# A change to a kernel

A Trainium2 kernel in Tile. Each change is traced through the code before it is run; then its result is given, and at the end why.

## The inputs

From the reference program:

~~~python
kernel_name = 'mk_xattn_ffn_d2_seqx_r4_1d46a8'
~~~

The reference program's inputs, by name, type and shape:

~~~text
x: float32 [2, 1024, 256]
ctx_1024: float32 [2, 77, 256]
fside_1x1xSxS2_0: float32 [1, 1, 1024, 77]
mask_BxSxS2_if1: int32 [2, 1024, 77]
L0_xattn_Wq: float32 [256, 256]
L0_xattn_Wk: float32 [256, 256]
L0_xattn_Wv: float32 [256, 256]
L0_xattn_Wo: float32 [256, 256]
L0_ffn_router_w: float32 [32, 256]
L0_ffn_router_bias: float32 [32]
L0_ffn_gate_w: float32 [32, 128, 256]
L0_ffn_up_w: float32 [32, 128, 256]
L0_ffn_down_w: float32 [32, 256, 128]
L0_ffn_sgate_w: float32 [512, 256]
L0_ffn_sup_w: float32 [512, 256]
L0_ffn_sdown_w: float32 [256, 512]
L1_xattn_Wq: float32 [256, 256]
L1_xattn_bq: float32 [256]
L1_xattn_Wk: float32 [256, 256]
L1_xattn_bk: float32 [256]
L1_xattn_Wv: float32 [256, 256]
L1_xattn_bv: float32 [256]
L1_xattn_Wo: float32 [256, 256]
L1_xattn_bo: float32 [256]
L1_ffn_gate_w: float32 [8, 256]
L1_ffn_gate_b: float32 [8]
L1_ffn_expert_bias: float32 [8]
L1_ffn_w1: float32 [8, 256, 1024]
L1_ffn_b1: float32 [8, 1024]
L1_ffn_w2: float32 [8, 1024, 256]
L1_ffn_b2: float32 [8, 256]
~~~

## The kernel

This version passes the check below. Parts that the changes do not touch are left out, as marked.

~~~python
from contextlib import ExitStack
import concourse.bass as bass
import concourse.bass_isa as bass_isa
import concourse.tile as tile
from concourse import mybir
from concourse.masks import make_identity
from concourse._compat import with_exitstack
F32 = mybir.dt.float32
I32 = mybir.dt.int32
BF16 = mybir.dt.bfloat16
F16 = mybir.dt.float16
AF = mybir.ActivationFunctionType
ALU = mybir.AluOpType
AX = mybir.AxisListType
PSUM = bass.MemoryType.PSUM
P = 128
D = 256
KC = D // P
B = 2
S = 1024
N = B * S
NT = N // P
TPB = S // P
NB = N // 512
H = 16
DH = D // H
HG = 8
NG = H // HG
SK = 77
RW = HG * SK
NV = (RW + P - 1) // P
# ... lines 32 to 35 left out
NP = H // 2
KR = 3 * 2 * DH
VW = DH + 1
VSEG = [(0, 3, 0), (1, 3, 3 * VW), (3, 3, 6 * VW), (4, 3, 9 * VW), (6, 2, 12 * VW)]
VC = 14 * VW
RUNS = [(0, 4), (4, 4), (8, 4), (12, 4)]
NSD = 1
BT = 2
EPS = 1e-5
@with_exitstack
def tile_xattn_ffn(ctx: ExitStack, tc: tile.TileContext, t_in, out):
    nc = tc.nc
    const = ctx.enter_context(tc.tile_pool(name="const", bufs=1))
    small = ctx.enter_context(tc.tile_pool(name="small", bufs=4))
    dram = ctx.enter_context(tc.tile_pool(name="dram", bufs=1, space=bass.MemoryType.DRAM))
    hd = dram.tile([N, D + E0], F32, tag="hd", name="hd")
    hx = dram.tile([N, 2 * D], F32, tag="hx", name="hx")
    yd = dram.tile([NS0 * P, D], F32, tag="yd", name="yd")
    x = const.tile([P, NT, D], F32, tag="x", name="x")
    ctxT = const.tile([P, KC, B, SK], F32, tag="ctx", name="ctx")
    def load_x(t0, t1):
        nc.sync.dma_start(x[:, t0:t1, :], t_in["x"][:, t0:t1, :])
    ident = const.tile([P, P], F32, tag="ident", name="ident")
    make_identity(nc, ident)
    ident_b = const.tile([P, P], BF16, tag="ident_b", name="ident_b")
    nc.vector.tensor_copy(ident_b, ident)
    vmask = const.tile([P, NV, HG], F32, tag="vmask", name="vmask")
# ... lines 63 to 71 left out
    def counter(shape, pattern, base, mult, dt, nm):
        ii = small.tile(shape, I32, tag="cnt_" + nm, name=nm + "i", bufs=1)
        nc.gpsimd.iota(ii, pattern=pattern, base=base, channel_multiplier=mult)
        f = const.tile(shape, dt, tag=nm, name=nm)
        nc.vector.tensor_copy(f, ii)
        return f
# ... lines 78 to 82 left out
    tokx = const.tile([P, NT, TOPK], F16, tag="tokx", name="tokx")
    nc.vector.tensor_copy(tokx, tok1[:, :, None].to_broadcast([P, NT, TOPK]))
    iota_e = const.tile([P, P, 16], F16, tag="iota_e", name="iota_e")
    nc.gpsimd.tensor_copy(iota_e, iota_f[:, :, None].to_broadcast([P, P, 16]))
    ones_b = const.tile([P, 512], BF16, tag="ones_b", name="ones_b")
    nc.gpsimd.memset(ones_b, 1.0)
    ustr = const.tile([P, P], BF16, tag="ustr", name="ustr")
# ... lines 90 to 93 left out
    uu = const.tile([P, 2, E0], BF16, tag="uu", name="uu")
# ... lines 95 to 100 left out
    hp = small.tile([P, 1], I32, tag="hp", name="hp", bufs=1)
    nc.gpsimd.iota(hp, pattern=[[0, 1]], base=0, channel_multiplier=1)
    nc.vector.tensor_scalar(hp, hp, 4, 1, ALU.arith_shift_right, ALU.bitwise_and)
    pmask = const.tile([P, 2], F32, tag="pmask", name="pmask")
    nc.vector.tensor_copy(pmask[:, 1:2], hp)
    nc.vector.tensor_scalar(pmask[:, 0:1], pmask[:, 1:2], -1.0, 1.0, ALU.mult, ALU.add)
    nhalf = const.tile([P, 8], F32, tag="nhalf", name="nhalf")
    nc.gpsimd.memset(nhalf, -0.5)
    selk = const.tile([P, 4, 2, KR], F16, tag="selk", name="selk")
# ... lines 110 to 114 left out
    selv = const.tile([SK, NV, P], F16, tag="selv", name="selv")
# ... lines 116 to 121 left out
    vm = const.tile([P, B * NG, VC // VW], F32, tag="vm", name="vm")
# ... lines 123 to 127 left out
    def load(shape, src, nm):
        d = const.tile(shape, F32, tag=nm, name=nm)
        nc.sync.dma_start(d, src)
        return d
    def ln_begin(t0, nt):
        d = dict(t0=t0, nt=nt)
        for nm, sh in (("st", [P, nt, 6]), ("mv", [P, nt, 2]), ("v", [P, nt]), ("r0", [P, nt]), ("q", [P, nt])):
            d[nm] = small.tile(sh, F32, tag=f"ln{nm}{nt}", name="ln" + nm)
        return d
    def ln_stats(d, i):
        nc.vector.bn_stats(d["st"][:, i, :], x[:, d["t0"] + i, :])
    def ln_aggr(d):
        for i in range(d["nt"]):
            nc.vector.bn_aggr(d["mv"][:, i, :], d["st"][:, i, :])
    def ln_var(d):
        nc.vector.tensor_scalar(d["v"], d["mv"][:, :, 1], EPS, None, ALU.add)
    def ln_root(d):
        nc.gpsimd.tensor_tensor(d["r0"], d["v"], nhalf[:, : d["nt"]], ALU.pow)
    def ln_newton(d, i):
        r0, q = d["r0"], d["q"]
        if i == 0:
            nc.vector.tensor_tensor(q, r0, r0, ALU.mult)
        elif i == 1:
            nc.vector.tensor_tensor(q, q, d["v"], ALU.mult)
        elif i == 2:
            nc.vector.tensor_scalar(q, q, -0.5, 1.5, ALU.mult, ALU.add)
        else:
            nc.vector.tensor_tensor(q, r0, q, ALU.mult)
    def ln_shift(d):
        nc.vector.scalar_tensor_tensor(d["r0"], d["mv"][:, :, 0], -1.0, d["q"], ALU.mult, ALU.mult)
    def ln_apply(d, i, dst):
        nc.scalar.activation(
            dst, x[:, d["t0"] + i, :], AF.Identity,
            bias=d["r0"][:, i : i + 1], scale=d["q"][:, i : i + 1],
        )
    def rows_of(dst, t0, nt):
        return dst[t0 * P : (t0 + nt) * P, :].rearrange("(i p) d -> p i d", p=P)
    def pow2(bound, pool, nm, least):
        n = bound.shape[1]
        b = pool.tile([P, n], F32, tag=nm + "b", name=nm + "b")
        nc.vector.tensor_scalar(b, bound, least, None, ALU.max)
        e = pool.tile([P, n], I32, tag=nm + "e", name=nm + "e")
        nc.vector.tensor_scalar(e, b.bitcast(I32), 0x7F800000, None, ALU.bitwise_and)
        s = pool.tile([P, 2, n], F32, tag=nm + "s", name=nm + "s")
        nc.vector.tensor_scalar(
            s[:, 0, :].bitcast(I32), e, -1.0, float((127 + 127 + 14) << 23), ALU.mult, ALU.add
        )
        nc.vector.tensor_scalar(s[:, 1, :].bitcast(I32), e, -float(14 << 23), None, ALU.add)
        return s[:, 0, :], s[:, 1, :]
    def greatest(src, rows, pool, nm, n=1):
        m = pool.tile([P, 2, n], F32, tag=nm + "m", name=nm + "m")
        if rows < P:
            nc.vector.memset(m[:, 0, :], 0.0)
        nc.vector.tensor_reduce(
            m[:rows, 0, :], src, AX.XY if len(src.shape) == 3 and n == 1 else AX.X, ALU.max,
            apply_absolute_value=True,
        )
        nc.gpsimd.partition_all_reduce(m[:, 1, :], m[:, 0, :], P, bass_isa.ReduceOp.absmax)
        return m[:, 1, :]
    def three_rows(vec, pool, nm):
        v = pool.tile([3, D], F32, tag="tr_v", name=nm + "v")
        nc.sync.dma_start(v, vec.partition_broadcast(3))
        parts = []
        for i in range(3):
            p = pool.tile([3, D], BF16, tag=f"tr_p{i}", name=f"{nm}p{i}")
# ... lines 193 to 196 left out
        r = const.tile([P, D], BF16, tag=nm, name=nm)
# ... lines 198 to 203 left out
    def attn_prep(l, ap, wk, ps, tag, w, maski=None):
        o = {"wq": w[:, 0], "wo": w[:, 3]}
        pk = ps.tile([P, NG, B * SK], F32, tag=tag, name="pk")
# ... lines 207 to 215 left out
        else:
            kT = wk.tile([P, NG, B * SK], F32, tag="kT", name="kT", bufs=1)
# ... lines 218 to 222 left out
        qs = ap.tile([P, 1], F32, tag="qbs", name="qbs")
        if l == 1:
            bb = greatest(bq, P, ap, "bb")
            nc.vector.scalar_tensor_tensor(qs, qb, 256.0, bb, ALU.mult, ALU.add)
        else:
            nc.vector.tensor_scalar(qs, qb, 256.0, None, ALU.mult)
        o["sq"], iq = pow2(qs, ap, "sq", 2.0 ** -15)
        sk, ik = pow2(kb, ap, "sk", 2.0 ** -15)
        k16 = wk.tile([P, 2, NG, B * SK], F16, tag="k16", name="k16", bufs=1)
        nc.scalar.activation(k16[:, 0], kT, AF.Copy, scale=sk)
        nc.vector.scalar_tensor_tensor(k16[:, 1], kT, sk, k16[:, 0], ALU.mult, ALU.subtract)
        beta = ap.tile([P, 1], F32, tag="beta", name="beta")
# ... lines 235 to 237 left out
        KS = ap.tile([KR, NP, 2, B * SK], F16, tag="KS", name=f"KS{l}")
        o["KS"] = KS
        for j0 in range(0, NP, 3):
            n = min(3, NP - j0)
            pr = ps.tile([KR, 3, B * SK], F32, tag=tag, name="pr")
# ... lines 243 to 254 left out
        pv = ps.tile([SK, B, D], F32, tag=tag, name="pv")
# ... lines 256 to 262 left out
        else:
            v = wk.tile([SK, B, D], F32, tag="v", name="v", bufs=1)
# ... lines 265 to 268 left out
        v16 = wk.tile([SK, 2, B * D], F16, tag="v16", name="v16", bufs=1)
# ... lines 270 to 274 left out
        VB = ap.tile([P, 2, B * NG, VC], F16, tag="VB", name=f"VB{l}")
# ... lines 276 to 281 left out
        for hl in range(2):
            for b in range(B):
                pr = ps.tile([P, NG, nseg, DH], F32, tag=tag, name="pr")
# ... lines 285 to 296 left out
        if l == 1:
            o["mask"] = ap.tile([P, NT, SK], BF16, tag="negm", name="negm")
            nc.vector.tensor_scalar(o["mask"], maski, 0.0, -(2.0 ** 100), ALU.is_equal, ALU.mult)
            yield o
    def attention(l, op, sli, pools, hook, add_y=None):
        work, ps_mm, ps_sc, ps_o, ps_r = pools
        if True:
            qd = dram.tile([2, D, N], F16, tag=f"qd{l}", name=f"qd{l}")
            BW = BT * P
            blocks = [dict() for _ in range(NT // BT)]
            def q_gather(m, j):
                for i in range(2):
                    t, k = BT * m + (2 * j + i) % BT, (2 * j + i) // BT
                    nc.gpsimd.indirect_dma_start(
                        x[:, t, :], None, yd,
                        bass.IndirectOffsetOnAxis(ap=sli[:, t, k : k + 1], axis=0),
                        compute_op=ALU.add,
                    )
            def q_stats(i):
                def go(m):
                    if i == 0:
                        blocks[m]["ln"] = ln_begin(BT * m, BT)
                    if l == 1:
                        add_y(BT * m + i)
                    ln_stats(blocks[m]["ln"], i)
                return go
            def q_aggr(m):
                ln_aggr(blocks[m]["ln"])
            def q_var(m):
                ln_var(blocks[m]["ln"])
            def q_root(m):
                ln_root(blocks[m]["ln"])
            def q_newton(i):
                return lambda m: ln_newton(blocks[m]["ln"], i)
            def q_shift(m):
                ln_shift(blocks[m]["ln"])
            def q_apply(i):
                def go(m):
                    d = blocks[m]["ln"]
                    if i == 0:
                        d["h"] = work.tile([P, BT, D], F32, tag="lnh", name="lnh", bufs=2)
                    ln_apply(d, i, d["h"][:, i, :])
                return go
            def q_turn(m):
                hT = work.tile([P, BT, KC, P], F32, tag="hT", name="hT", bufs=2)
                pt = ps_mm.tile([P, BT, KC, P], F32, tag="mm", name="pt")
                h = blocks[m]["ln"]["h"]
                for i in range(BT):
                    for kc in range(KC):
                        nc.tensor.transpose(pt[:, i, kc, :], h[:, i, kc * P : (kc + 1) * P], ident)
                nc.scalar.copy(hT, pt)
                blocks[m]["hT"] = hT
            def q_proj(g):
                def go(m):
                    if g == 0:
                        blocks[m]["pq"] = ps_mm.tile([P, NG, BW], F32, tag="mm", name="pq")
                    pq = blocks[m]["pq"]
                    for kc in range(KC):
                        nc.tensor.matmul(
                            pq[:, g, :].rearrange("p (i c) -> p i c", i=BT),
                            op["wq"][:, kc, g * P : (g + 1) * P],
                            blocks[m]["hT"][:, :, kc, :],
                            start=(kc == 0), stop=(kc == KC - 1 and l == 0),
                        )
                    if l == 1:
# ... lines 362 to 366 left out
            def q_hi(m):
                q16 = work.tile([P, 2, NG, BW], F16, tag="q16", name="q16", bufs=2)
                nc.scalar.activation(q16[:, 0], blocks[m]["pq"], AF.Copy, scale=op["sq"])
                blocks[m]["q16"] = q16
            def q_lo(m):
                q16 = blocks[m]["q16"]
                nc.vector.scalar_tensor_tensor(
                    q16[:, 1], blocks[m]["pq"], op["sq"], q16[:, 0], ALU.mult, ALU.subtract
                )
            def q_lay(m):
                c = slice(m * BW, (m + 1) * BW)
                for hl in range(2):
                    nc.sync.dma_start(
                        qd[hl, :, c].rearrange("(g p) c -> p g c", p=P), blocks[m]["q16"][:, hl]
                    )
            def q_take(m):
                c = slice(m * BW, (m + 1) * BW)
                q = work.tile([KR, NP, BW], F16, tag="QS", name="QS", bufs=2)
                for i, hl in enumerate((0, 0, 1)):
                    nc.sync.dma_start(
                        q[32 * i : 32 * i + 32], qd[hl, :, c].rearrange("(j r) c -> r j c", r=32)
                    )
                blocks[m] = dict(QS=q)
# ... lines 390 to 392 left out
            def scores(u):
                t, g = units[u]
                KS = op["KS"]
                sc = ps_sc.tile([P, HG, P], F32, tag="sc", name="sc")
                q = blocks[t // BT]["QS"]
                c = slice((t % BT) * P, (t % BT + 1) * P)
                for i in range(2):
                    for j in range(2):
                        pr = 4 * g + 2 * i + j
                        nc.tensor.matmul(
                            sc[:, 2 * (2 * i + j) : 2 * (2 * i + j) + 2, :SK], q[:, pr, c],
                            KS[:, pr].rearrange("p i (b k) -> p i b k", b=B)[:, :, t // TPB, :],
                            start=(j == 0), stop=(j == 1 and l == 0),
                        )
                    if l == 1:
# ... lines 408 to 413 left out
            def bias_or_max(u):
                t, g = units[u]
                sck = st[u]["sc"][:, :, :SK]
                a = work.tile([P, HG, SK], F32, tag="a", name="a", bufs=5)
                mx = small.tile([P, HG], F32, tag="mx", name="mx")
                st[u].update(a=a, mx=mx)
                if l == 0:
# ... lines 421 to 423 left out
                    )
                else:
                    nc.vector.tensor_reduce(mx, sck, AX.X, ALU.max)
            def shift(u):
                sc, a, mx = st[u].pop("sc"), st[u]["a"], st[u].pop("mx")
                mxb = mx[:, :, None].to_broadcast([P, HG, SK])
                if l == 0:
                    nc.vector.tensor_reduce(mx, a, AX.X, ALU.max)
                    nc.gpsimd.tensor_tensor(a, a, mxb, ALU.subtract)
                else:
                    nc.vector.tensor_tensor(a, sc[:, :, :SK], mxb, ALU.subtract)
            def exps(u):
                a = st[u]["a"]
                nc.scalar.activation(a, a, AF.Exp, scale=1.0 if l == 0 else op["beta"])
            def weights(u):
                p16 = work.tile([P, 2, NV * P], F16, tag="p16", name="p16")
                nc.vector.memset(p16[:, :, RW:], 0.0)
                st[u]["p16"] = p16
            def high(u):
                nc.scalar.copy(st[u]["p16"][:, 0, :RW], st[u]["a"].rearrange("p h k -> p (h k)"))
            def turn(u):
                a, p16 = st[u].pop("a"), st[u].pop("p16")
                eng = nc.gpsimd
                eng.tensor_tensor(
                    p16[:, 1, :RW], a.rearrange("p h k -> p (h k)"), p16[:, 0, :RW], ALU.subtract
                )
                pT = work.tile([P, 2 * NV, P], F16, tag="pT", name="pT", bufs=5)
                nc.sync.dma_start_transpose(pT, p16.rearrange("p a c -> p (a c)"))
                st[u]["pT"] = pT
            def values(u):
                t, g = units[u]
                q = (t // TPB) * NG + g
                VB = op["VB"]
                pT = st[u].pop("pT")
                po = ps_o.tile([P, HG, VW], F32, tag="po", name="po")
                pf = po.rearrange("p h d -> p (h d)")
                order = [(j, 0, 0) for j in (0, 2, 4, 1, 3)]
                order += [(j, a, b) for j in range(NV) for a, b in ((0, 1), (1, 0))]
                for n, (j, a, b) in enumerate(order):
                    r = min(P, RW - j * P)
                    h0, nh, c0 = VSEG[j]
                    nc.tensor.matmul(
                        pf[:, h0 * VW : (h0 + nh) * VW], pT[:r, a * NV + j, :],
                        VB[:r, b, q, c0 : c0 + nh * VW],
                        start=(n == 0), stop=(n == len(order) - 1),
                    )
                st[u]["po"] = po
            outs = {}
            def recip(u):
                st[u]["rs"] = small.tile([P, HG], F32, tag="rs", name="rs")
                nc.vector.reciprocal(st[u]["rs"], st[u]["po"][:, :, DH])
            def norm(u):
                t, g = units[u]
                s = st.pop(u)
                if g == 0:
                    outs[t] = work.tile([P, D], F32, tag="oN", name="oN")
                nc.vector.tensor_tensor(
                    outs[t][:, g * P : (g + 1) * P].rearrange("p (h d) -> p h d", d=DH),
                    s["po"][:, :, :DH], s["rs"][:, :, None].to_broadcast([P, HG, DH]), ALU.mult,
                )
            def out_turn(t):
                o = outs.pop(t)
                pt = ps_mm.tile([P, KC, P], F32, tag="mm", name="pt")
                for kc in range(KC):
                    nc.tensor.transpose(pt[:, kc, :], o[:, kc * P : (kc + 1) * P], ident)
                oT = work.tile([P, KC, P], F32, tag="oT", name="oT")
                nc.scalar.copy(oT, pt)
                outs[t] = oT
            def out_proj(t):
                oT = outs.pop(t)
                pw = ps_mm.tile([P, D], F32, tag="mm", name="pw")
                for kc in range(KC):
                    nc.tensor.matmul(
                        pw, oT[:, kc, :], op["wo"][:, kc, :],
                        start=(kc == 0), stop=False,
                    )
                if l == 1:
                    nc.tensor.matmul(pw, ones_b[:, :P], op["bo3"], start=False, stop=False)
                nc.tensor.matmul(pw, ident, x[:, t, :], start=False, stop=True)
                outs[t] = pw
            def out_add(t):
                nc.scalar.copy(x[:, t, :], outs.pop(t))
            stages = [
                (0, "A", q_stats(0)), (0, "B", q_stats(1)), (1, "A", q_aggr), (1, "B", q_var),
                (1, "R", q_root), (2, "A", q_newton(0)), (2, "B", q_newton(1)),
                (2, "C", q_newton(2)), (3, "A", q_newton(3)), (3, "B", q_shift), (3, "E", q_apply(0)),
                (3, "E", q_apply(1)), (4, "T", q_turn), (5, "T", q_proj(0)), (5, "T", q_proj(1)),
                (5, "E", q_hi), (6, "A", q_lo), (6, "S", q_lay),
                (7, "S", q_take),
            ]
            lead = 9
            if l == 0:
                stages = [
                    (0, "A", q_stats(0)), (0, "B", q_stats(1)), (1, "A", q_aggr), (1, "B", q_var),
                    (2, "P", q_root), (2, "B", q_newton(0)), (2, "C", q_newton(1)),
                    (3, "A", q_newton(2)), (3, "B", q_newton(3)), (4, "A", q_shift), (4, "E", q_apply(0)),
                    (4, "E", q_apply(1)), (5, "T", q_turn), (6, "T", q_proj(0)), (6, "T", q_proj(1)),
                    (7, "E", q_hi), (8, "A", q_lo), (8, "S", q_lay),
                    (9, "S", q_take),
                ]
                lead = 12
            lag = 5
            per = BT * NG
            ahead = 2 * BT + 1
            first = -lead - (2 if l == 1 else 0)
            def at(i, fn, count=nu):
                if 0 <= i < count:
                    fn(i)
            def at_tile(i, fn):
                if i % 2 == 0:
                    at(i // 2, fn, NT)
            for i in range(first, nu + lag + 6):
                hook(i, 0)
                def extras(place):
                    for m in range(len(blocks)):
                        for after, where, fn in stages:
                            if where == place and after == i - (per * m - lead):
                                fn(m)
                at(i + 1, scores)
                at(i - lag, values)
                at_tile(i - lag - 2, out_turn)
                at_tile(i - lag - 3, out_proj)
                extras("T")
                extras("P")
                at(i - 2, turn)
                at(i, bias_or_max)
                extras("A")
                hook(i, 1)
                at(i, shift)
                at(i - lag, recip)
                extras("B")
                extras("R")
                extras("C")
                at(i - 1, weights)
                at(i - lag, norm)
                at(i - 1, exps)
                extras("E")
                at(i - 1, high)
                at_tile(i - lag - 3, out_add)
                hook(i, 2)
                extras("S")
                if l == 1:
                    if i == first:
                        for j in range(2 * BT):
                            q_gather(0, j)
                    for m in range(1, len(blocks)):
                        j = i - (per * m - lead - ahead)
                        if 0 <= j < 2 * BT:
                            q_gather(m, j)
    def rank(k, g, t0, nt, work, ps):
        ne, kk, mask = k["ne"], k["kk"], k["mask"]
        mk = mask[:, t0 : t0 + nt, :]
        R = ps.tile([P, nt, ne], F32, tag="mm", name="R")
        mms = [(0, ustr, mk)]
        for t in range(nt - 1):
            mms.append((
                t + 1, ones_b[:, :P],
                mask[:, t0 + t : t0 + t + 1, :].to_broadcast([P, nt - 1 - t, ne]),
            ))
        for q in range(g):
            mms.append((0, ones_b[:, :P], k["msum"][:, q, None, :].to_broadcast([P, nt, ne])))
        for n, (t, a, b) in enumerate(mms):
            nc.tensor.matmul(R[:, t:, :], a, b, start=(n == 0), stop=(n == len(mms) - 1))
        with nc.allow_low_precision(reason="integers up to 16"):
            nc.vector.tensor_reduce(
                k["msum"][:, g, :], mk.rearrange("p t e -> p e t"), AX.X, ALU.add
            )
        yield
        Vm = k["Vm"][:, t0 : t0 + nt, :]
        nc.vector.scalar_tensor_tensor(Vm, R, 1.0, mk, ALU.add, ALU.mult)
        m = work.tile([P, nt, 8], F32, tag=f"mr{ne}", name="mr", bufs=1)
        if kk > 1:
            V = work.tile([P, nt, ne], F32, tag=f"Vr{ne}", name="Vr", bufs=1)
            nc.vector.tensor_tensor(V, mk, ebase[:, None, :].to_broadcast([P, nt, ne]), ALU.mult)
            nc.vector.tensor_tensor(V, V, Vm, ALU.add)
            for t in range(nt):
                nc.vector.max(m[:, t, :], V[:, t, :])
        else:
            nc.vector.tensor_reduce(m[:, :, 0:1], Vm, AX.X, ALU.add)
        yield
        pi = work.tile([P, nt, kk], I32, tag=f"pi{ne}", name="pi", bufs=1)
        nc.vector.tensor_scalar(pi, m[:, :, :kk], -1.0, None, ALU.add)
        nc.vector.tensor_scalar(pi, pi, P - 1, None, ALU.bitwise_and)
        pf = work.tile([P, nt * kk], F16, tag=f"pf{ne}", name="pf", bufs=1)
        nc.vector.tensor_copy(pf, pi.rearrange("p t k -> p (t k)"))
        yield
        oa = k["oa"][g]
        sh = [P, P, nt * kk]
        nc.vector.tensor_tensor(
            oa, iota_e[:, :, : nt * kk], pf[:, None, :].to_broadcast(sh), ALU.is_equal
        )
        yield
        tk = tokx[:, t0 : t0 + nt, :kk]
        if kk > 1:
            tk = tk.rearrange("p t k -> p (t k)")
        else:
            tk = tk[:, :, 0]
        nc.vector.tensor_tensor(oa, oa, tk[:, None, :].to_broadcast(sh), ALU.mult)
        yield
    def slots(k, ng, work, ps):
        ne, kk, ns, mask = k["ne"], k["kk"], k["ns"], k["mask"]
        cnt = ps.tile([ne, P], F32, tag="mm", name="cnt")
        for g in range(ng):
            nc.tensor.matmul(
                cnt, k["msum"][:, g, :], ones_b[:, :P], start=(g == 0), stop=(g == ng - 1)
            )
        ci = work.tile([ne, P], I32, tag=f"ci{ne}", name="ci", bufs=1)
        nc.vector.tensor_scalar(ci, cnt, float(P - 1), None, ALU.add)
        nc.vector.tensor_scalar(ci, ci, 7, None, ALU.arith_shift_right)
        cb = work.tile([ne, P], BF16, tag=f"cb{ne}", name="cb", bufs=1)
        nc.vector.tensor_copy(cb, ci)
        po = ps.tile([P, 2, ne], F32, tag="mm", name="po")
        nc.tensor.matmul(po, cb, uu[:ne, :, :ne], start=True, stop=True)
        off = work.tile([P, 2, ne], F32, tag=f"off{ne}", name="off", bufs=1)
        nc.vector.tensor_copy(off, po)
        yield
        ce = work.tile([P, ne], F32, tag=f"ce{ne}", name="ce", bufs=1)
        nc.vector.tensor_scalar(ce, off[:, 1, :], iota_p, None, ALU.is_le)
        es_ = work.tile([P, 1], F32, tag=f"es{ne}", name="es", bufs=1)
        nc.vector.tensor_reduce(es_, ce, AX.X, ALU.add)
        Vm = k["Vm"]
        m = work.tile([P, NT, 8], F32, tag=f"m8{ne}", name="m8", bufs=1)
        for g, (t0, nt) in enumerate(RUNS):
            V = work.tile([P, nt, ne], F32, tag=f"V{ne}", name="V", bufs=2)
# ... lines 648 to 652 left out
            if g == 0:
                nc.vector.tensor_scalar(es_, es_, float(ne - 1), None, ALU.min)
                pe = ps.tile([1, P], F32, tag="mm", name="pe")
# ... lines 656 to 668 left out
        si = work.tile([P, NT, kk], I32, tag=f"si{ne}", name="si", bufs=1)
        nc.vector.tensor_scalar(si, sli, 7, None, ALU.arith_shift_right)
        sf = work.tile([P, NT * kk], F16, tag=f"sf{ne}", name="sf", bufs=1)
        nc.vector.tensor_copy(sf, si.rearrange("p t k -> p (t k)"))
        yield
        mp = ps.tile([P, ns], F32, tag="mm", name="mp")
        for g, (t0, nt) in enumerate(RUNS):
            n = nt * kk
            ob = work.tile([P, ns, n], F16, tag=f"ob{ne}", name="ob", bufs=1)
# ... lines 678 to 681 left out
            for i in range(n):
                nc.tensor.matmul(
                    mp, k["oa"][g][:, :, i], ob[:, :, i],
                    start=(g == 0 and i == 0), stop=(g == ng - 1 and i == n - 1),
                )
            yield
# ... lines 688 to 690 left out
    def slot_tiles(pool, ne, kk, ns):
        k = dict(ne=ne, kk=kk, ns=ns)
        k["sli"] = const.tile([P, NT, kk], I32, tag=f"sli{ne}", name="sli")
        k["tok"] = const.tile([P, ns], F32, tag=f"tok{ne}", name="tok")
        k["gi"] = const.tile([P, ns], I32, tag=f"gi{ne}", name="gi")
        k["ei"] = const.tile([1, P], I32, tag=f"ei{ne}", name="ei")
        k["mask"] = pool.tile([P, NT, ne], BF16, tag=f"mask{ne}", name="mask")
        k["msum"] = pool.tile([P, len(RUNS), ne], BF16, tag=f"msum{ne}", name="msum")
        k["Vm"] = pool.tile([P, NT, ne], F32, tag=f"Vm{ne}", name="Vm")
        k["oa"] = [
            pool.tile([P, P, nt * kk], F16, tag=f"oa{ne}_{g}", name="oa")
# ... lines 702 to 704 left out
    def shared_weights(wk):
        o = {}
        wsh = wk.tile([P, 3, 1024], F32, tag="wsh", name="wsh")
        nc.sync.dma_start(wsh, t_in["w_shared"])
        wr = wk.tile([P, KC * E0], F32, tag="wr0", name="wr0")
# ... lines 710 to 712 left out
        m = pers.tile([P, 2, 4], F32, tag="wsm", name="wsm")
# ... lines 714 to 722 left out
        il = pers.tile([P, 4], F32, tag="wil", name="wil")
        nc.vector.tensor_scalar(il, inv, 2.0 ** -11, None, ALU.mult)
        gu = pers.tile([P, 1], F32, tag="wgu", name="wgu")
# ... lines 726 to 728 left out
        o["cu"] = pers.tile([P, 1], F32, tag="wcu", name="wcu")
        nc.vector.tensor_scalar(o["cu"], il[:, 1:2], sh, None, ALU.mult)
        o["iy"] = pers.tile([P, 1], F32, tag="wiy", name="wiy")
# ... lines 732 to 734 left out
        w16 = pers.tile([P, 2, 3, 1024], F16, tag="w16", name="w16")
        wr16 = pers.tile([P, 2, KC, E0], F16, tag="wr16", name="wr16")
# ... lines 737 to 746 left out
    HL = ((0, 0), (0, 1), (1, 0))
    def turned(h, ps):
        pt = ps.tile([P, 2, D], F32, tag="mm", name="pt")
        for a in range(2):
            for kc in range(KC):
                nc.tensor.transpose(
                    pt[:, a, kc * P : (kc + 1) * P], h[:, a, kc * P : (kc + 1) * P], ident
                )
        return pt
# ... lines 756 to 771 left out
    def route0(k, t0, nt, hT, work, ps):
        o, sc, G, m8, mask = k["sw"], k["sc"], k["G"], k["m8"], k["mask"]
        d = ln_begin(t0, nt)
        yield from ln_steps(d)
        hs = []
        for i in range(0, nt, 2):
            h = work.tile([P, 2, D], F32, tag="lnh", name="lnh", bufs=2)
# ... lines 779 to 795 left out
        pl = ps.tile([P, nt, E0], F32, tag="mm", name="pl")
        for i in range(nt):
            for n, (a, b) in enumerate(HL):
                for kc in range(KC):
                    nc.tensor.matmul(
                        pl[:, i, :], hT[:, i, a, kc, :], o["wr"][:, b, kc, :],
                        start=(n == 0 and kc == 0), stop=(n == 2 and kc == KC - 1),
                    )
        yield
        sh = [P, nt, E0]
        ts = slice(t0, t0 + nt)
        s = work.tile(sh, F32, tag="rs", name="rs", bufs=1)
# ... lines 808 to 810 left out
        m = small.tile([P, nt], F32, tag=f"rm{nt}", name="rm")
# ... lines 812 to 816 left out
        sm = small.tile([P, nt], F32, tag=f"rsm{nt}", name="rsm")
# ... lines 818 to 822 left out
        mx = work.tile([P, nt, 8], F32, tag="mx8", name="mx8", bufs=1)
# ... lines 824 to 827 left out
        left = work.tile([P, nt, E0 + 4], F32, tag="left", name="left", bufs=1)
        for i in range(nt):
            nc.vector.match_replace(left[:, i, :], m8[:, t0 + i, :], sc[:, t0 + i, :], -8.0)
        sm = small.tile([P, nt], F32, tag=f"rsn{nt}", name="rsn")
# ... lines 832 to 835 left out
    def gates0(sm, p, G, ts, sh):
        nc.vector.tensor_scalar(sm, sm, 1e-12, None, ALU.max)
        nc.vector.reciprocal(sm, sm)
        nc.vector.tensor_tensor(G[:, ts, :], p, sm[:, :, None].to_broadcast(sh), ALU.mult)
        nc.sync.dma_start(rows_of(hd[:, D:], ts.start, ts.stop - ts.start), G[:, ts, :])
    NHC = HS0 // P
    def shared_products(o, hT, i, c, dst):
        for q, (a, b) in enumerate(HL):
            for kc in range(KC):
                nc.tensor.matmul(
                    dst.rearrange("p (t n) -> p t n", t=4),
                    o["w"][:, b, i, kc * HS0 + c * P : kc * HS0 + (c + 1) * P],
                    hT[:, :, a, kc, :],
                    start=(q == 0 and kc == 0), stop=(q == 2 and kc == KC - 1),
                )
    def shared_gate(o, hT, sg, ps, tag):
        for c in range(0, NHC, 2):
            pg = ps.tile([P, 2, 512], F32, tag=tag, name="pg")
            for a in range(2):
                shared_products(o, hT, 0, c + a, pg[:, a, :])
            yield
            nc.scalar.activation(sg[:, c : c + 2, :], pg, AF.Silu, scale=o["ig"])
            yield
    def shared_rest(o, hT, sg, wk, ps, tag, done):
        h16 = wk.tile([P, 2, NHC, 512], F16, tag="h16", name="h16", bufs=1)
        w16 = o["w"]
        gs = {}
        for c in range(NHC + 1):
            if c < NHC:
                if sg is None:
                    pg = ps.tile([P, 512], F32, tag=tag, name="pg")
                    shared_products(o, hT, 0, c, pg)
                    gs[c] = wk.tile([P, 512], F32, tag="ssg", name="ssg", bufs=2)
                    nc.scalar.activation(gs[c], pg, AF.Silu, scale=o["ig"])
                else:
                    gs[c] = sg[:, c, :]
                pu = ps.tile([P, 512], F32, tag=tag, name="pu")
                shared_products(o, hT, 1, c, pu)
            yield
            if c > 0:
                nc.vector.tensor_tensor(
                    h16[:, 1, c - 1, :], gs[c - 1], h16[:, 0, c - 1, :], ALU.subtract
                )
            if c < NHC:
                nc.vector.scalar_tensor_tensor(gs[c], pu, o["cu"], gs[c], ALU.mult, ALU.mult)
                nc.scalar.copy(h16[:, 0, c, :], gs[c])
            yield
        for i in range(0, 4, 2):
            py = ps.tile([P, 2, D], F32, tag=tag, name="py")
            for a in range(2):
                for q, (u, v) in enumerate(HL):
                    for c in range(NHC):
                        nc.tensor.matmul(
                            py[:, a, :], h16[:, u, c, (i + a) * P : (i + a + 1) * P],
                            w16[:, v, 2, c * D : (c + 1) * D],
                            start=(q == 0 and c == 0), stop=(q == 2 and c == NHC - 1),
                        )
            yield
            done(i, py)
            yield
    def experts0(k, w0, es, hook):
        work = es.enter_context(tc.tile_pool(name="f0s", bufs=3))
        ps_t = es.enter_context(tc.tile_pool(name="f0_t", bufs=2, space=PSUM))
        ps_u = es.enter_context(tc.tile_pool(name="f0_u", bufs=2, space=PSUM))
        ps_e = es.enter_context(tc.tile_pool(name="f0_e", bufs=1, space=PSUM))
        ps_o = es.enter_context(tc.tile_pool(name="f0_o", bufs=2, space=PSUM))
        st = {}
        def take(s):
            hs = work.tile([P, D + E0], F32, tag="hs", name="hs", bufs=7)
            nc.gpsimd.indirect_dma_start(
                hs, None, hd, bass.IndirectOffsetOnAxis(ap=k["gi"][:, s : s + 1], axis=0),
            )
            st[s] = dict(h=hs)
        def turn(s):
            pt = ps_t.tile([P, KC, P], F32, tag="pt", name="pt")
            for kc in range(KC):
                nc.tensor.transpose(pt[:, kc, :], st[s]["h"][:, kc * P : (kc + 1) * P], ident)
            hT = work.tile([P, KC, P], F32, tag="hsT", name="hsT")
            nc.vector.tensor_copy(hT, pt)
            st[s]["hT"] = hT
        def up(s):
            e = regs[s]
            pu = ps_u.tile([P, 2, F0], F32, tag="pu", name="pu")
# ... lines 919 to 923 left out
            sg = work.tile([P, F0], F32, tag="sg", name="sg")
            nc.scalar.activation(sg, pu[:, 0, :], AF.Silu)
            he = work.tile([P, F0], F32, tag="he", name="he")
            nc.vector.tensor_tensor(he, sg, pu[:, 1, :], ALU.mult)
            st[s]["he"] = he
        def mid(s):
            pt = ps_e.tile([P, P], F32, tag="pe", name="pe")
            nc.tensor.transpose(pt, st[s]["he"], ident)
            heT = work.tile([P, P], F32, tag="heT", name="heT")
            nc.vector.tensor_copy(heT, pt)
            st[s]["heT"] = heT
        def down(s):
            e = regs[s]
            po = ps_o.tile([P, D], F32, tag="po", name="po")
            nc.tensor.matmul(
                po, st[s]["heT"], w0[:, bass.ds(e, 1), 2 * D : 3 * D], start=True, stop=True
            )
            y = work.tile([P, D], F32, tag="y", name="y")
            gate = st[s]["h"][:, D:][:, bass.ds(regs_a[s], 1)]
            nc.scalar.activation(y, po, AF.Copy, scale=gate)
            nc.sync.dma_start(yd[s * P : (s + 1) * P, :], y)
            del st[s]
        regs, regs_a = {}, {}
        RB = 8
        def get_regs(s):
            n = min(RB, NS0 - s)
            for r, e in ((regs, mybir.EngineType.PE), (regs_a, mybir.EngineType.Activation)):
                v = nc.values_load_multi_w_load_instructions(
                    k["ei"][0:1, s : s + n], min_val=0, max_val=E0 - 1, engines=[e],
                    skip_runtime_bounds_check_because="a count of at most 31 experts",
                )[1]
                for i in range(n):
                    r[s + i] = v[i]
# ... lines 957 to 960 left out
        for s in range(NS0 + 2):
            if s % RB == RB // 2 and s + RB // 2 < NS0:
                get_regs(s + RB // 2)
            if s + 4 < NS0:
# ... lines 965 to 974 left out
    def route1(k, t0, nt, work, ps):
# ... lines 976 to 978 left out
        s = work.tile([P, nt, E1], F32, tag="gl", name="gl", bufs=2)
        hs = []
        for i in range(0, nt, 2):
            h = work.tile([P, 2, D], F32, tag="lnh", name="lnh", bufs=2)
# ... lines 983 to 987 left out
        hT = work.tile([P, nt, D], F32, tag="hTr", name="hTr", bufs=1)
# ... lines 989 to 993 left out
        pl = ps.tile([P, nt, E1], F32, tag="mm", name="pl")
# ... lines 995 to 1004 left out
        m = small.tile([P, nt], F32, tag=f"fm{nt}", name="fm")
# ... lines 1006 to 1010 left out
        cm = small.tile([P, nt], F32, tag=f"fc{nt}", name="fc")
# ... lines 1012 to 1016 left out
    def experts1(k, es):
        wp = es.enter_context(tc.tile_pool(name="f1w", bufs=3))
        work = es.enter_context(tc.tile_pool(name="f1s", bufs=2))
        ps_t = es.enter_context(tc.tile_pool(name="f1_t", bufs=2, space=PSUM))
        ps_h = es.enter_context(tc.tile_pool(name="f1_h", bufs=4, space=PSUM))
        ps_o = es.enter_context(tc.tile_pool(name="f1_o", bufs=2, space=PSUM))
# ... lines 1023 to 1028 left out
        def weights(s):
            w = wp.tile([P, 2 * 2048 + nf], F32, tag="w1", name="w1")
            b2 = wp.tile([P, D], F32, tag="b2", name="b2")
            nc.sync.dma_start(w, t_in["w_exp1"][:, bass.ds(ev[s], 1), :])
            nc.sync.dma_start(b2, t_in["b2"][bass.ds(ev[s], 1), :].partition_broadcast(P))
            st.setdefault(s, {}).update(w=w, b2=b2)
        def take(s):
            hs = wp.tile([P, 2 * D], F32, tag="hs", name="hs", bufs=5)
            nc.gpsimd.indirect_dma_start(
                hs, None, hx, bass.IndirectOffsetOnAxis(ap=k["gi"][:, s : s + 1], axis=0),
            )
            st.setdefault(s, {})["h"] = hs
        def turn(s):
            u = st[s]
            pt = ps_t.tile([P, KC, P], F32, tag="pt", name="pt")
            for kc in range(KC):
                nc.tensor.transpose(pt[:, kc, :], u["h"][:, kc * P : (kc + 1) * P], ident)
            hT = work.tile([P, KC, P], F32, tag="hsT", name="hsT")
            nc.vector.tensor_copy(hT, pt)
            xb = work.tile([P, D], F32, tag="xb", name="xb")
            nc.gpsimd.tensor_tensor(xb, u["h"][:, D:], u["b2"], ALU.add)
            u.update(xb=xb, hT=hT)
        def up(s):
            u = st[s]
            w, hT = u["w"], u["hT"]
            h1 = work.tile([P, nf, P], F32, tag="h1", name="h1")
            for f in range(nf):
                ph = ps_h.tile([P, P], F32, tag="ph", name="ph")
# ... lines 1057 to 1062 left out
                if f % 2:
                    nc.vector.tensor_scalar(h1[:, f, :], ph, b, 0.0, ALU.add, ALU.max)
                else:
                    nc.scalar.activation(h1[:, f, :], ph, AF.Relu, bias=b)
            u["h1"] = h1
        def down(s):
            u = st.pop(s)
            po = ps_o.tile([P, D], F32, tag="po", name="po")
# ... lines 1071 to 1075 left out
            y = work.tile([P, D], F32, tag="y", name="y")
# ... lines 1077 to 1084 left out
        so = const.tile([P, NS1], F32, tag="sof", name="sof")
        nc.vector.tensor_scalar(so, k["tok"], 0.0, float(N + 1), ALU.is_equal, ALU.mult)
        nc.vector.tensor_tensor(so, so, k["tok"], ALU.add)
        k["so"] = const.tile([P, NS1], I32, tag="soi", name="soi")
# ... lines 1089 to 1105 left out
    def attn_pools(es, l):
        return (
            es.enter_context(tc.tile_pool(name=f"at{l}", bufs=3)),
            es.enter_context(tc.tile_pool(name=f"at{l}_mm", bufs=2, space=PSUM)),
            es.enter_context(tc.tile_pool(name=f"at{l}_sc", bufs=2, space=PSUM)),
            es.enter_context(tc.tile_pool(name=f"at{l}_o", bufs=1, space=PSUM)),
            es.enter_context(tc.tile_pool(name=f"at{l}_r", bufs=1, space=PSUM)),
        )
    def weave(main, fill, each=1):
        for n, _ in enumerate(main):
            if n % each == 0:
                next(fill, None)
    def runs(gens):
        gens = list(gens)
        at = [0]
        def step(i):
            while at[0] < len(gens):
                if i is not None and i < 8 * at[0] + 15:
                    return
                if next(gens[at[0]], gens) is gens:
                    at[0] += 1
                elif i is not None:
                    return
        return step
    def chain(*gens):
        for g in gens:
            yield from g
    ctx.enter_context(tc.manual_schedule())
    pers = ctx.enter_context(tc.tile_pool(name="pers", bufs=1))
    hTb = pers.tile([P, NT - 4 * NSD, 2, KC, P], F16, tag="hTb", name="hTb")
    es_d, es_w = ExitStack(), ExitStack()
    dp = es_d.enter_context(tc.tile_pool(name="dsp", bufs=1))
    k0 = slot_tiles(dp, E0, TOPK, NS0)
    k0["sc"] = dp.tile([P, NT, E0 + 4], F32, tag="sc", name="sc")
    k0["m8"] = dp.tile([P, NT, 8], F32, tag="m8r", name="m8r")
    for i in range(4):
        nc.gpsimd.memset(k0["sc"][:, :, E0 + i : E0 + i + 1], -2.0 - i)
        nc.gpsimd.memset(k0["m8"][:, :, 4 + i : 5 + i], -2.0 - i)
    k0["G"] = dp.tile([P, NT, E0], F32, tag="G", name="G")
    hTa = dp.tile([P, 4 * NSD, 2, KC, P], F16, tag="hTa", name="hTa")
    def hTs(t0, nt):
        if t0 < 4 * NSD:
            return hTa[:, t0 : t0 + nt]
        return hTb[:, t0 - 4 * NSD : t0 - 4 * NSD + nt]
    with ExitStack() as es:
        ap = es.enter_context(tc.tile_pool(name="at0c", bufs=1))
        pools = attn_pools(es, 0)
        w = ap.tile([P, 4, KC, D], F32, tag="w_att", name="w_att0")
        wl = lambda q, c: q.dma_start(w[:, c], t_in["attn_w0"][:, c])
        load_x(0, BT)
        wl(nc.scalar, 1)
        nc.scalar.dma_start(ctxT, t_in["ctxT"])
        wl(nc.sync, 0)
        wl(nc.scalar, 2)
        load_x(BT, 2 * BT)
        fside = ap.tile([P, TPB, SK], F32, tag="fside", name="fside")
        nc.scalar.dma_start(fside, t_in["fside"])
        load_x(2 * BT, 4 * BT)
        wl(nc.scalar, 3)
        load_x(4 * BT, NT)
        sw = shared_weights(ap)
        k0["sw"] = next(sw)
        bq = load([P, NG], t_in["bqr"], "bq")
        bk = load([P, NG], t_in["bkr"], "bk")
        bv = load([P, D], t_in["bv"].partition_broadcast(P), "bv")
        wr1 = load([P, KC, E1], t_in["w_gate1"], "wr1")
        gb1 = load([P, E1], t_in["gate_b"].partition_broadcast(P), "gb1")
        eb1 = load([P, E1], t_in["expert_bias"].partition_broadcast(P), "eb1")
        prep = attn_prep(0, ap, ap, pools[1], "mm", w)
        op0 = next(prep)
        op0["bias"] = fside
        steps = {-5: 1, -4: 3, -3: 1, -2: 9}
        early = runs(
            chain(route0(k0, t0, nt, hTs(t0, nt), dp, pools[4]), rank(k0, g, t0, nt, dp, pools[4]))
            for g, (t0, nt) in enumerate(RUNS[:-1])
        )
        def hook0(i, place):
            if place == 0:
                for _ in range(steps.get(i, 0)):
                    next(prep, None)
                if i >= -3 and i % 2:
                    next(sw, None)
            early(i)
        attention(0, op0, None, pools, hook0)
        early(None)
    w0p = es_w.enter_context(tc.tile_pool(name="f0w", bufs=1, side="right"))
    w0 = w0p.tile([P, E0, 3 * D], F32, tag="w0", name="w0")
    for q in range(8):
        nc.sync.dma_start(w0[:, 4 * q : 4 * q + 4, :], t_in["w_exp0"][:, 4 * q : 4 * q + 4, :])
    with ExitStack() as es:
        wk = es.enter_context(tc.tile_pool(name="sh", bufs=1))
        ps = es.enter_context(tc.tile_pool(name="d_mm", bufs=3, space=PSUM))
        pss = es.enter_context(tc.tile_pool(name="d_s", bufs=4, space=PSUM))
        def add_x(i, py):
            nc.vector.scalar_tensor_tensor(
                x[:, i : i + 2, :], py, k0["sw"]["iy"], x[:, i : i + 2, :], ALU.mult, ALU.add
            )
        fill = shared_rest(k0["sw"], hTs(0, 4), None, wk, pss, "s", add_x)
        g = len(RUNS) - 1
        t0, nt = RUNS[g]
        weave(
            chain(
                route0(k0, t0, nt, hTs(t0, nt), dp, ps), rank(k0, g, t0, nt, dp, ps),
                slots(k0, len(RUNS), wk, ps),
            ),
            fill, 2,
        )
        for _ in fill:
            pass
    es_d.close()
    with ExitStack() as es:
        ap = es.enter_context(tc.tile_pool(name="at1c", bufs=1))
        w = ap.tile([P, 4, KC, D], F32, tag="w_att", name="w_att1")
        nc.sync.dma_start(w, t_in["attn_w1"])
        op1 = {}
        with ExitStack() as e2:
            wk = e2.enter_context(tc.tile_pool(name="ap1", bufs=1))
            ps = e2.enter_context(tc.tile_pool(name="ap1_ps", bufs=1, space=PSUM))
            maski = wk.tile([P, NT, SK], I32, tag="maski", name="maski")
            nc.sync.dma_start(maski, t_in["mask"])
            prep = attn_prep(1, ap, wk, ps, "mm", w, maski)
            def hook1(s):
                if s == 3:
                    op1["bq3"] = three_rows(t_in["bq"], wk, "bq3")
                if s == 5:
                    op1["bo3"] = three_rows(t_in["bo"], wk, "bo3")
                if s >= 8 and s % 3 == 0:
                    op1.update(next(prep, op1))
            experts0(k0, w0, e2, hook1)
        es_w.close()
        dp = es_w.enter_context(tc.tile_pool(name="f1d", bufs=1, side="right"))
        k1 = slot_tiles(dp, E1, 1, NS1)
        with ExitStack() as e2:
            wk = e2.enter_context(tc.tile_pool(name="sh1", bufs=1))
            pools = attn_pools(e2, 1)
            sg = [wk.tile([P, NHC, 512], F32, tag=f"sg{n}", name="sg") for n in range(NB - 1)]
            ysh = {}
            def keep_y(n):
                def done(i, py):
                    if i == 0:
                        ysh[n] = wk.tile([P, 4, D], F32, tag="ysh", name="ysh", bufs=2)
                    nc.scalar.activation(ysh[n][:, i : i + 2, :], py, AF.Copy, scale=k0["sw"]["iy"])
                return done
            gates = [
                shared_gate(k0["sw"], hTs(4 * n, 4), sg[n - 1], pools[2], "sc") for n in range(1, NB)
            ]
            fill_r = [
                shared_rest(k0["sw"], hTs(4 * n, 4), sg[n - 1], wk, pools[4], "mm", keep_y(n))
                for n in range(1, NB)
            ]
            fill_a = chain(gates[0], fill_r[0])
            def add_y(t):
                if t >= 4:
                    nc.vector.tensor_tensor(x[:, t, :], x[:, t, :], ysh[t // 4][:, t % 4, :], ALU.add)
            early = runs(
                chain(route1(k1, t0, nt, dp, pools[4]), rank(k1, g, t0, nt, dp, pools[4]))
                for g, (t0, nt) in enumerate(RUNS[:-1])
            )
            def hook2(i, place):
                if i == -10:
                    for _ in fill_a:
                        pass
                    for _ in gates[1]:
                        pass
                elif i == -4 and place == 2:
                    for _ in gates[2]:
                        pass
                elif 0 <= i < 14 and place:
                    next(fill_r[1 + i // 7], None)
                early(i)
            attention(1, op1, k0["sli"], pools, hook2, add_y)
            early(None)
    with ExitStack() as e2:
        ps = e2.enter_context(tc.tile_pool(name="g_mm", bufs=4, space=PSUM))
        g = len(RUNS) - 1
        t0, nt = RUNS[g]
        for _ in chain(
            route1(k1, t0, nt, dp, ps), rank(k1, g, t0, nt, dp, ps), slots(k1, len(RUNS), dp, ps)
        ):
            pass
    with ExitStack() as es:
        for _ in experts1(k1, es):
            pass
    es_w.close()
def _layout(i):
    import numpy as np
    i = {k: np.asarray(v) for k, v in i.items()}
    def rows(a):
        c = a.shape[0] // P
        return a.reshape(c, P, -1).transpose(1, 0, 2)
    a = {}
    a["x"] = rows(i["x"].reshape(N, D))
    ct = i["ctx_1024"].reshape(B * SK, D).T
    a["ctxT"] = rows(ct).reshape(P, KC, B, SK)
    for l in range(2):
        ws = [rows(i[f"L{l}_xattn_W{c}"].T) for c in "qkvo"]
        a[f"attn_w{l}"] = np.stack(ws, axis=1)
    a["fside"] = rows(i["fside_1x1xSxS2_0"].reshape(S, SK))
    a["w_shared"] = np.stack(
        [rows(i[f"L0_ffn_{c}_w"].T).reshape(P, 1024) for c in ("sgate", "sup", "sdown")], axis=1
    )
    a["w_router"] = rows(i["L0_ffn_router_w"].T)
    a["router_bias"] = i["L0_ffn_router_bias"]
    def experts_in(w):
        return w.transpose(2, 0, 1).reshape(KC, P, E0, F0).transpose(1, 2, 0, 3).reshape(P, E0, D)
    gu = np.stack([experts_in(i[f"L0_ffn_{c}_w"]).reshape(P, E0, KC, F0) for c in ("gate", "up")], axis=3)
    a["w_exp0"] = np.concatenate(
        [gu.reshape(P, E0, 2 * D), i["L0_ffn_down_w"].transpose(2, 0, 1)], axis=2
    )
    a["mask"] = rows(i["mask_BxSxS2_if1"].reshape(N, SK))
    a["bqr"] = i["L1_xattn_bq"].reshape(NG, P).T
    a["bkr"] = i["L1_xattn_bk"].reshape(NG, P).T
    a["bv"] = i["L1_xattn_bv"]
    a["bq"] = i["L1_xattn_bq"]
    a["bo"] = i["L1_xattn_bo"]
    a["w_gate1"] = rows(i["L1_ffn_gate_w"].T)
    a["gate_b"] = i["L1_ffn_gate_b"]
    a["expert_bias"] = i["L1_ffn_expert_bias"]
    w1 = i["L1_ffn_w1"].reshape(E1, KC, P, F1).transpose(2, 0, 1, 3).reshape(P, E1, 2048)
    w2 = i["L1_ffn_w2"].reshape(E1, F1 // P, P, D).transpose(2, 0, 1, 3).reshape(P, E1, 2048)
    b1 = i["L1_ffn_b1"].reshape(E1, F1 // P, P).transpose(2, 0, 1)
    a["w_exp1"] = np.concatenate([w1, w2, b1], axis=2)
    a["b2"] = i["L1_ffn_b2"]
    return {k: np.ascontiguousarray(v) for k, v in a.items()}
def kernel(**inputs):
    import concourse.bacc as _bacc
    import concourse.tile as _tile
    from concourse import mybir as _mybir
    from concourse.bass_utils import run_bass_kernel_spmd as _run
    nc = _bacc.Bacc("TRN2", target_bir_lowering=False, num_devices=1)
    arrays, t_in = {}, {}
    for name, a in _layout(inputs).items():
        arrays[f"in_{name}_dram"] = a
        t_in[name] = nc.dram_tensor(
            f"in_{name}_dram", a.shape, _mybir.dt.from_np(a.dtype), kind="ExternalInput"
        ).ap()
    out = nc.dram_tensor("out_0_dram", (N, D), F32, kind="ExternalOutput").ap()
    with _tile.TileContext(nc) as tc:
        tile_xattn_ffn(tc, t_in, out)
    r = _run(nc, [arrays], core_ids=[0])
    return r.results[0]["out_0_dram"].reshape(B, S, D)
~~~

## The check

Each version is built for the chip and then run in the instruction-level simulator with its race detector on. The run must end, and the outputs must be finite and agree with the reference within bounds. A version can fail by a data race, a semaphore race, a deadlock, NaN or inf, wrong values, a read of memory that it has not written, or a refusal by the build. The simulator fills memory that was never written with NaN and refuses most reads of bytes that still belong to an earlier tile. Tile gives a tile its slot at its first write; tiles of one tag take their slots in the order in which the code first writes them, while other ready work may be reordered; a deadlock over slots is found when the kernel is built. The race detector takes semaphore waits and drains, with what follows from them, as order. Queue order serves between TensorE's matmuls and transposes, except in the row-tile case below; on another engine it does not order a compute instruction's write after an earlier compute instruction's read, whatever the distance. It also counts as data races, when nothing orders them, two engines on one PSUM bank and 32-partition quadrant, reads included; two matmuls from different row tiles of one tiling mode into one bank and quadrant; and two Pool instructions in which different Q7 cores both read or both write the same 16 partitions, the cores being counted from each operand's start partition. A wait on an engine's compute instruction covers its earlier compute instructions. Most reads of SBUF or PSUM bytes last written under another tensor's name are refused, padding included.

## Change 1, to the kernel above

~~~diff
--- before.py
+++ after.py
@@ -536,8 +536,9 @@
                 hook(i, 0)
                 def extras(place):
                     for m in range(len(blocks)):
+                        begin = per * m - lead - (1 if m == 1 else 0)
                         for after, where, fn in stages:
-                            if where == place and after == i - (per * m - lead):
+                            if where == place and after == i - begin:
                                 fn(m)
                 at(i + 1, scores)
                 at(i - lag, values)
@@ -1250,7 +1251,9 @@
                 shared_gate(k0["sw"], hTs(4 * n, 4), sg[n - 1], pools[2], "sc") for n in range(1, NB)
             ]
             fill_r = [
-                shared_rest(k0["sw"], hTs(4 * n, 4), sg[n - 1], wk, pools[4], "mm", keep_y(n))
+                shared_rest(
+                    k0["sw"], hTs(4 * n, 4), sg[n - 1], wk, pools[1 if n == 1 else 4], "mm", keep_y(n)
+                )
                 for n in range(1, NB)
             ]
             fill_a = chain(gates[0], fill_r[0])
@@ -1262,15 +1265,17 @@
                 for g, (t0, nt) in enumerate(RUNS[:-1])
             )
             def hook2(i, place):
-                if i == -10:
+                if i == -10 and place == 0:
                     for _ in fill_a:
                         pass
                     for _ in gates[1]:
                         pass
+                    for _ in range(2):
+                        next(gates[2])
                 elif i == -4 and place == 2:
                     for _ in gates[2]:
                         pass
-                elif 0 <= i < 14 and place:
+                elif 2 <= i < 14 and (place or i < 6):
                     next(fill_r[1 + i // 7], None)
                 early(i)
             attention(1, op1, k0["sli"], pools, hook2, add_y)
~~~

### Trace

1. The hunks in order.
 - `extras`: the origin of block m=1's stages moves one iteration earlier, in both layers. It touches the `small` LN tags, `lnh`, `hT`, `q16`, `QS`, PSUM tag "mm" of `ps_mm`, and DRAM `qd`.
 - `fill_r`: for n=1 `shared_rest` takes `pu` and `py` from `pools[1]` (at1_mm, bufs=2) rather than `pools[4]` (at1_r, bufs=1).
 - `hook2`, i=-10: restricted to place 0, with two steps of `gates[2]` added (tag "sc", `sg[2]`).
 - `hook2`, fill range: now 2..13, with place 0 added for i<6. It touches `h16`, `ysh` and at1_r "mm".

2. Layer 1 timing. `per = BT * NG` = 4 and lead = 9. Block 0 begins at -9, block 1 at -6 (was -5), block 2 at -1, block 4 at 7, block 6 at 15. Does any stage of block 1 fall before `first`? `first` = -9-2 = -11, so -6 is reached. In layer 0 lead = 12 and first = -12; block 1 begins at -9, also reached.

3. Does block 1 read `x` before its gathers? The gather index is j = i-(4-9-5) = i+10, so j=0..3 are issued at i=-10..-7. `q_stats(0)` for m=1 now runs at -6, place "A", after the fourth gather. The instruction order is still gathers then `bn_stats`, and Tile puts the completion wait on the `x` slices. `add_y` does nothing for t=2,3 because of `if t >= 4`. In layer 0, `load_x(BT, 2 * BT)` precedes attention. Closed.

4. Layer 1 rotation. Block 1: `lnh` at -2-3 = -5 (m=0 took its own at -6 at the earliest stage 3, freed by its turn at -5), `q_turn` at -2, `q_proj` and `q_hi` at -1, `q_lo` and `q_lay` at 0, `q_take` at 1. Correction of the first item: for m=0 stage 3 is i=-6, for m=1 it is i=-3, and m=0's turn is at -5, so two `lnh` slots suffice. For `QS`: block 0 takes one at -2, block 1 the other at 1, and block 2 at 6. Block 0's scores (four units) end at i=2 if units run tile by tile, so block 2 has a slot. "mm": `pq` of block 0 is freed by `q_lo` at -3, before `pt` of block 1 at -2. `pq` of block 1 lives -1..0; block 2's turn is at 3. `out_turn` starts at i=7. No third live tile appears.

5. Layer 0 rotation, where `attn_prep` shares tag "mm" (bufs=2). Block 0: turn -7, proj -6, hi -5, lo -4. Block 1 now: turn -4, proj -3, hi -2, lo -1, lay -1, take 0 (each was one later). Prep steps run in place 0: one at -5, three at -4, one at -3, nine at -2.
 At -4 the order is the three prep steps, then `q_turn(1)` at "T", then `q_lo(0)` at "A". So `pt` of block 1 is allocated while `pq` of block 0 is live. That uses both slots; `nc.scalar.copy(hT, pt)` frees one at once. A third live tile arises there only if prep holds a PSUM tile over the yield at the end of -4. The yields sit in left-out lines of `attn_prep`, so this cannot be decided and is carried as risk.

6. At -3, `pq` of block 1 is allocated, and it lives to -1. At -2 the nine prep steps run with one slot left. Do they need two at once? The printed parts take `pr` (three trips over j0 = 0, 3, 6), `pv`, then `pr` for four (hl, b) pairs, one after another. Each pair's tile has its own declaration and the steps run back to back, so one slot serves if each is drained in its trip. The same single-slot condition already holds at -4, where three steps run beside the live `pq` of block 0. No printed line keeps two.

7. Is `op["sq"]` ready for the earlier `q_hi(1)` at -2? `q_hi(0)` at -5 already uses it, so yes. Layer 0 `QS`: takes at -3 and 0, then block 2 (begin -4) at 5; block 0's last score is at i=2. `q16`: made at -5, -2 and 3, with lays at -4, -1, 4. Closed.

8. `pools[1]` for n=1. Bytes: `pu` is [P,512] F32 = 2048, `py` is [P,2,256] F32 = 2048, the attention `pt` is 2*2*128*4 = 2048. The slot stays one bank: 2 + 4 + 1 + 1 = 8 banks, as before. The whole generator runs at i=-10, before the first attention "mm" tile at -5. Each `pu` is read by the `scalar_tensor_tensor` in the next half-step, and each `py` by `done`. Each 512-column matmul stays in one bank, with `start` first in its own region; `py`'s two halves share a bank but are sequential, the first group complete before the second's start. The Trainium skill's PSUM page says the start clears bits and not data, so the first half survives.

9. `gates[2]` early. 1024 = KC*HS0 gives HS0 = 512 and NHC = 4, so `shared_gate` has four yields. Two `next` calls do c=0: matmuls, then Silu into `sg[2][:, 0:2]`, and the "sc" slot is drained. No StopIteration. At -4 place 2 the loop finishes c=2, before `scores(0)` at i=-1. `hTs(12, 4)` is `hTb[:, 8:12]`, filled by the last `route0` run. The place test matters: unguarded, places 1 and 2 would step further; it is guarded.

10. Fill count. `shared_rest` yields 2*5 + 2*2 = 14 times. New calls to `fill_r[1]`: i=2..5 give 4*3 = 12, and i=6 gives 2 (places 1, 2): 14. `fill_r[2]`: i=7..13 times 2 = 14. The fourteenth call includes `done(2, py)`. Is `ysh[2]` ready for t=8? Block 4's stats run at i=7 "A", after i=6 place 2. t=10 is block 5 at 11. `ysh[3]` ends at 13, and block 6 starts at 15. The work fits with no slack at block 4.

11. `ysh` bufs=2: `ysh[3]` is first written on call 12, i=12 place 2. Readers of `ysh[1]` (t=4..7) are blocks 2 and 3 at -1 and 3, so they precede. `h16` bufs=1: n=2's last read is at i=6 or earlier, and n=3 starts at i=7. at1_r "mm": n=2 and n=3 are sequential, and `early` does nothing below i=15. Closed.

12. Weighing. Every count in layer 1 closes. The riskiest new access is `pt` of block 1 in layer 0 at i=-4, beside the live `pq` of block 0; the printed closing line is `nc.scalar.copy(hT, pt)`, with a hidden yield placement in `attn_prep` left as the doubt. If that failed, it would be a slot deadlock at build. The forecast is a pass.

Verdict before the run: it passes the check (chance of passing: 77 in 100).

### Result

The version passed the check.

## Why change 1 passed

A near version read memory that it had not written, or went out of bounds:

~~~text
RuntimeError: Attempt to read data for sbuf tensor ysh_6434 (id: 1122) accessed memory that's potentially conflicting with
  - w0_2373 (line 1193, id: 405)
~~~

From that version to this one:

~~~diff
--- before.py
+++ after.py
@@ -1276,5 +1276,5 @@
                     for _ in gates[2]:
                         pass
-                elif 2 <= i < 14 and (place or i < 5):
+                elif 2 <= i < 14 and (place or i < 6):
                     next(fill_r[1 + i // 7], None)
                 early(i)
~~~

The easiest place to break was the fill count in `hook2`. With `NHC` = 4, `shared_rest` yields 2*5 + 2*2 = 14 times, and call 14 is the one that runs `done(2, py)`. From i=7, `1 + i // 7` selects `fill_r[2]`, so `fill_r[1]` (n=2) must get all 14 calls at i=2..6. `(place or i < 6)` gives three calls at each of i=2..5 and two at i=6: 12 + 2 = 14.

The near version's `i < 5` gives 9 + 2 + 2 = 13. Call 13 issues the matmuls of the second `py`, and `done(2, py)` is never emitted, so `ysh[2][:, 2:4, :]` stays unwritten. `add_y` reads it for t=10 and t=11, when block 5 begins at 20-9 = 11. The message refuses a read of `ysh` whose bytes conflict with `w0`. That the tile is `ysh[2]` is likely: it is the second `ysh` tile of `bufs=2`, so no earlier `ysh` filled its slot. The deciding rule is the check's: most reads of SBUF or PSUM bytes last written under another tensor's name are refused.

In this version call 12 writes the first half at i=5 (block 4 reads at 7), and call 14 the second at i=6. `fill_r[2]` gets 7*2 = 14 calls, ending at i=13, before block 6 at 15.

On a chip. No chip run of this version is shown, and a pass in the simulator leaves that open.

The trace in hindsight. The forecast was right. Step 10 decided it, with 14 yields against 12 + 2 calls.

Step 4 is false in "`lnh` at -2-3 = -5": block 1 begins at -6 and takes it at -3, as the step's own correction says. Step 10 is false in "no slack at block 4": block 4 reads t=8 and t=9 at i=7, written by call 12 at i=5. Call 14's half is first read at i=11. What has no spare is the call count before i=7.

Steps 5 and 6 rested on left-out yields of `attn_prep`. The pass settles that no slot deadlock arises there. Step 12 ranked that place as riskiest, while the near version broke at the count of step 10.

To carry over. When a change moves the calls that step a generator, count its yields against the calls before the index switches to the next generator, and find which call performs the last write that a later read needs.
